# Graph attention with edge features, degree sort, residual and row normalisation

A Trainium2 kernel in raw Bass, and a series of changes to it. Each change is traced through the code, then its result is given.

The kernel runs in three stages, each with one instruction stream per engine ordered by explicit semaphores. `tables_stage` splits the source ids into low and high digits, counts them with one-hot matmuls into `ps_hist` and `ps_sign`, and builds the q table in SBUF and the k/v table in `kv_dram`. `sort_stage` walks 808 chunks of 512 edges, forms each edge's record from the k/v rows and the edge attributes, and scatters it to its sorted row of `rec_dram`; `flag` selects a window branch or a general gather branch. `attend_stage` takes 98 blocks of 128 nodes, gathers 56 records per node, with passes of 16 more where `more` asks for them, applies a softmax with its maximum and sums the messages. The rows of `y` are then centred, scaled and stored in seven groups of 14 blocks.

## The inputs

The reference program's inputs, by name, type and shape:

~~~text
x: float32 [12500, 64]
src: int32 [412500]
dst: int32 [412500]
edge_attr_18: float32 [412500, 18]
L0_gnn_qkv_w: float32 [64, 128]
L0_gnn_qkv_b: float32 [128]
L0_gnn_k_rpe_w: float32 [18, 32]
L0_gnn_k_rpe_b: float32 [32]
L0_gnn_q_rpe_w: float32 [18, 32]
L0_gnn_q_rpe_b: float32 [32]
L0_gnn_v_rpe_w: float32 [18, 64]
L0_gnn_v_rpe_b: float32 [64]
~~~

## The kernel

This version passes the check below. Parts that the changes do not touch are left out, as marked.

~~~python
import math
from contextlib import ExitStack
import numpy as np
import concourse.bass as bass
from concourse import mybir
F32 = mybir.dt.float32
BF16 = mybir.dt.bfloat16
I16 = mybir.dt.int16
I32 = mybir.dt.int32
ALU = mybir.AluOpType
ACT = mybir.ActivationFunctionType
AX = mybir.AxisListType
P = 128
N, E = 12500, 412500
DIM, H, D = 64, 4, 8
DH, VD = H * D, DIM // H
ATTR = 18
NB = math.ceil(N / P)
NN = NB * P
CT = 4
CE = CT * P
NU = 8
NS = 4
NCH = math.ceil(E / (CE * NU)) * NU
EP = NCH * CE
NT = NCH * CT
KV = DH + DIM
REC = KV + H
K0, V0 = H, H + DH
ROW = 104
WP = 101
WG = NCH // WP
WIN = 32
K_ROWS = WIN + ATTR + 1
FEAT = KV + DH
BIG = 1.0e30
S0 = 56
SP = 16
SUM = 4
RB = 4
GN = 14
SX = 16
RROWS = EP + S0 + SX
XG = 7
# ... lines 45 to 47 left out
def gnn_kernel(nc, x, xT, src_lin, src_tiles, dst_lin, dst_tiles, attr, qkv_w, qkv_b, k_rpe_w, k_rpe_b,
               q_rpe_w, q_rpe_b, v_rpe_w, v_rpe_b, out):
    id_dram = nc.dram_tensor("id_dram", (NCH, 3, CE), I16, kind="Internal").ap()
    win_dram = nc.dram_tensor("win_dram", (NCH,), I32, kind="Internal").ap()
    over_dram = nc.dram_tensor("over_dram", (NCH,), F32, kind="Internal").ap()
    kv_dram = nc.dram_tensor("kv_dram", (NN, KV), F32, kind="Internal").ap()
    rec_dram = nc.dram_tensor("rec_dram", (RROWS, ROW), F32, kind="Internal").ap()
    with ExitStack() as keep:
        def kept(name, shape, dt=F32):
            return keep.enter_context(nc.sbuf_tensor(name, shape, dt))
        T = dict(
            iota_row=kept("iota_row", [P, P], BF16),
            iota_f=kept("iota_f", [P, P]),
# ... lines 61 to 73 left out
        T["lo_f"] = digits.enter_context(nc.sbuf_tensor("lo_f", [P, NT], F32))
        T["hi_f"] = digits.enter_context(nc.sbuf_tensor("hi_f", [P, NT], F32))
        T["src_f"] = digits.enter_context(nc.sbuf_tensor("src_f", [P, NT], F32))
# ... lines 77 to 82 left out
def tables_stage(nc, T, xT, src_lin, src_tiles, dst_lin, qkv_w, qkv_b, k_rpe_w, k_rpe_b,
# ... lines 84 to 87 left out
    base, deg, w_attr = (T[k] for k in ("base", "deg", "w_attr"))
    win_row, flag = T["win_row"], T["flag"]
    GT, PAIRS, NG = 16, 8, 2
    SIGNS = 6
    HPAIRS = (GT - SIGNS) // 2
    GROUPS = NT // GT
    HEAD = XG * GT
    NXG = NB // XG
    with ExitStack() as ctx:
        def sb(name, shape, dt=F32):
            return ctx.enter_context(nc.sbuf_tensor(name, shape, dt))
        def sem(name):
            return ctx.enter_context(nc.semaphore(name))
# ... lines 101 to 124 left out
        signs = sb("signs", [P, NB + 1])
        zeros = sb("zeros", [P, P], BF16)
        w_qkv = sb("w_qkv", [DIM + 1, 2 * DH + DIM])
        xt = [sb(f"xt{i}", [DIM + 1, XG * P]) for i in range(2)]
        spare = T["y"][:, :, :].rearrange("p b f -> p (b f)")
        kvt = [spare[:, i * XG * KV:(i + 1) * XG * KV].rearrange("p (b f) -> p b f", b=XG) for i in range(2)]
        tail = sb("tail", [S0 + SX, ROW])
        ps_hist = ctx.enter_context(nc.psum_tensor("ps_hist", [P, 512], F32))
        ps_sign = ctx.enter_context(nc.psum_tensor("ps_sign", [P, 512], F32))
        ps_half = ctx.enter_context(nc.psum_tensor("ps_half", [P, 512], F32))
        ps_row = ctx.enter_context(nc.psum_tensor("ps_row", [P, 512], F32))
        ps_x = [ctx.enter_context(nc.psum_tensor(f"ps_x{i}", [P, 8, P], F32)) for i in range(2)]
        src_in, srcl_in, dst_in = sem("src_in"), sem("srcl_in"), sem("dst_in")
        w_zero, w_in, wq_in, x_ones = sem("w_zero"), sem("w_in"), sem("wq_in"), sem("x_ones")
        iotas, consts, diag = sem("iotas"), sem("consts"), sem("diag")
        steps = sem("steps")
        lo_made, lo_out = sem("lo_made"), sem("lo_out")
        loc_made, loc_out = sem("loc_made"), sem("loc_out")
        win_made, win_out, win_in, flag_made = sem("win_made"), sem("win_out"), sem("win_in"), sem("flag_made")
        narrowed, widened, src_wide, src_first = sem("narrowed"), sem("widened"), sem("src_wide"), sem("src_first")
        one_rows, tallied = sem("one_rows"), sem("tallied")
        half_made, half_copied, hi_signs = sem("half_made"), sem("half_copied"), sem("hi_signs")
        sums_made, rows_summed = sem("sums_made"), sem("rows_summed")
        tail_zero, tail_out = sem("tail_zero"), sem("tail_out")
        x_in = [sem(f"x_in{i}") for i in range(2)]
        x_done, q_read = sem("x_done"), sem("q_read")
        kv_made = sem("kv_made")
        kv_out = [sem(f"kv_out{i}") for i in range(2)]
        n_w = 6
        row_parts = ((0, WP // 32 * 32), (WP // 32 * 32, WP))
        block = ctx.enter_context(nc.Block())
        @block.sync
        def _(sp):
            for c0, c1, arrived in ((0, HEAD, src_first), (HEAD, NT, src_in)):
                sp.dma_start(src_i[:, c0:c1], src_tiles[:, c0:c1]).then_inc(arrived, 16)
            sp.dma_start(w_qkv[0:DIM, :], qkv_w).then_inc(wq_in, 16)
            sp.dma_start(w_qkv[DIM:DIM + 1, :], row_of(qkv_b)).then_inc(wq_in, 16)
            sp.wait_ge(x_ones, 2)
            for i in range(2):
                sp.dma_start(xt[i][0:DIM, :], xT[:, i * XG * P:(i + 1) * XG * P]).then_inc(x_in[i], 16)
            for linear, rows, arrived in ((dst_lin, dst_l, dst_in), (src_lin, srcl_i, srcl_in)):
                linear = linear.rearrange("(p g e) -> p g e", p=WP, g=WG)
                for p0, p1 in row_parts:
                    sp.dma_start(rows[p0:p1, :, :], linear[p0:p1, :, :]).then_inc(arrived, 16)
            sp.wait_ge(w_zero, 1)
            for c, w, b in ((0, k_rpe_w, k_rpe_b), (DH, v_rpe_w, v_rpe_b), (KV, q_rpe_w, q_rpe_b)):
                n = w.shape[1]
                sp.dma_start(w_attr[WIN:WIN + ATTR, c:c + n], w).then_inc(w_in, 16)
                sp.dma_start(w_attr[K_ROWS - 1:K_ROWS, c:c + n], row_of(b)).then_inc(w_in, 16)
            sp.wait_ge(win_made, 2)
            sp.dma_start(win_dram.rearrange("(p g) -> p g", p=WP), win_i[:, :]).then_inc(win_out, 16)
            sp.dma_start(over_dram.rearrange("(p g) -> p g", p=WP), over[:, :]).then_inc(win_out, 16)
            sp.wait_ge(loc_made, WG)
            ids = id_dram.rearrange("(p g) k e -> p g k e", p=WP)
# ... lines 179 to 187 left out
            sp.wait_ge(tail_zero, 1)
            sp.dma_start(rec_dram[EP:RROWS, :], tail[:, :]).then_inc(tail_out, 16)
            def table_out(g, i):
                sp.wait_ge(kv_made, g + 1)
                sp.dma_start(kv_dram[bass.ds(g * XG * P, XG * P), :].rearrange("(b p) f -> p b f", p=P),
                             kvt[i][:, :, :]).then_inc(kv_out[i], 16)
            with sp.Fori(0, NXG // 2 - 1) as it:
                for i in range(2):
                    sp.wait_ge(x_done, 2 * it + i + 1)
                    sp.dma_start(xt[i][0:DIM, :], xT[:, bass.ds((2 * it + 2 + i) * XG * P, XG * P)]).then_inc(x_in[i], 16)
                    table_out(2 * it + i, i)
            for i in range(2):
# ... lines 200 to 208 left out
        def _(pool):
            pool.iota(iota_i[:, :], pattern=[[1, P]], base=0, channel_multiplier=0).then_inc(iotas, 1)
            pool.iota(iota_pi[:, :], pattern=[[0, 1]], base=0, channel_multiplier=1).then_inc(iotas, 1)
            pool.memset(ident[:, :], 0.0).then_inc(diag, 1)
            pool.memset(later[:, :], 1.0).then_inc(diag, 1)
            pool.wait_ge(diag, 2)
            pool.affine_select(out=ident[:, :], in_=ident[:, :], compare_op=ALU.not_equal, fill=1.0,
                               base=0, pattern=[[-1, P]], channel_multiplier=1).then_inc(diag, 1)
            pool.affine_select(out=later[:, :], in_=later[:, :], compare_op=ALU.is_gt, fill=0.0,
                               base=0, pattern=[[1, P]], channel_multiplier=-1).then_inc(diag, 1)
            pool.memset(tail[:, :], 0.0).then_inc(tail_zero, 1)
            pool.wait_ge(src_first, 16)
            pool.wait_ge(src_in, 16)
            pool.tensor_copy(src_f[:, :], src_i[:, :]).then_inc(src_wide, 1)
            pool.wait_ge(src_wide, 1)
            pool.wait_ge(diag, 4)
        @block.vector
        def _(dve):
            n = 0
            def step(ins):
                nonlocal n
                n += 1
                ins.then_inc(steps, 1)
                dve.wait_ge(steps, n)
            dve.memset(xt[0][DIM:DIM + 1, :], 1.0).then_inc(x_ones, 1)
            dve.memset(xt[1][DIM:DIM + 1, :], 1.0).then_inc(x_ones, 1)
            dve.memset(w_attr[:, :], 0.0).then_inc(w_zero, 1)
            dve.memset(zeros[:, :], 0.0).then_inc(consts, 1)
            dve.memset(ones[:, :], 1.0).then_inc(consts, 1)
            dve.wait_ge(iotas, 2)
            dve.tensor_copy(iota_row[:, :], iota_i[:, :]).then_inc(consts, 1)
            dve.tensor_copy(iota_f[:, :], iota_i[:, :]).then_inc(consts, 1)
            dve.tensor_copy(iota_p[:, :], iota_pi[:, :]).then_inc(consts, 1)
            dve.wait_ge(consts, 5)
            dve.tensor_single_scalar(cols_half[:, :], iota_f[:, 0:NB + 1], -0.5, ALU.add).then_inc(half_made, 1)
            step(dve.tensor_copy(value[:, :, :], iota_row[:, :].unsqueeze(2).broadcast_to((P, P, 2))))
            def digits(part, c0, c1):
                dve.wait_ge(src_in if part else src_first, 16)
                step(dve.tensor_single_scalar(dig_i[:, c0:c1], src_i[:, c0:c1], P - 1, ALU.bitwise_and))
                dve.tensor_copy(lo_w[:, c0:c1], dig_i[:, c0:c1]).then_inc(narrowed, 1)
                dve.wait_ge(narrowed, 2 * part + 1)
                step(dve.tensor_single_scalar(dig_i[:, c0:c1], src_i[:, c0:c1], 7, ALU.arith_shift_right))
                dve.tensor_copy(hi_w[:, c0:c1], dig_i[:, c0:c1]).then_inc(narrowed, 1)
                dve.wait_ge(narrowed, 2 * part + 2)
            def one_hots(g, i):
                def tiles(t, pairs, n):
                    return t[:, bass.ds(GT * g, 2 * pairs)].rearrange("p (k a t) -> p k a t", a=1, t=2).broadcast_to((P, pairs, n, 2))
                dve.wait_ge(tallied, g + 1)
                dve.tensor_tensor(h_lo[i][:, :, :, :], value[:, :, :].unsqueeze(1).broadcast_to((P, PAIRS, P, 2)), tiles(lo_w, PAIRS, P),
                                  ALU.is_equal)
                dve.tensor_tensor(h_hi[i][:, :, :, :], value[:, 0:NB, :].unsqueeze(1).broadcast_to((P, HPAIRS, NB, 2)), tiles(hi_w, HPAIRS, NB),
                                  ALU.is_equal).then_inc(one_rows, 1)
            FIRST = 12
            digits(0, 0, HEAD)
            with dve.Fori(0, HEAD // GT // NG) as it:
                for i in range(NG):
                    one_hots(NG * it + i, i)
            digits(1, HEAD, NT)
            with dve.Fori(HEAD // GT // NG, FIRST // NG) as it:
                for i in range(NG):
                    one_hots(NG * it + i, i)
            dve.wait_ge(dst_in, 32)
            step(dve.tensor_reduce(win_f[:, :], dst_l[:, :, :], AX.X, ALU.min))
            step(dve.tensor_single_scalar(win_f[:, :], win_f[:, :], float(NN - WIN), ALU.min))
            step(dve.tensor_reduce(over[:, :], dst_l[:, :, :], AX.X, ALU.max))
            step(dve.tensor_single_scalar(over[:, :], over[:, :], float(N - 1), ALU.min))
            dve.tensor_copy(win_i[:, :], win_f[:, :]).then_inc(win_made, 1)
            dve.tensor_sub(over[:, :], over[:, :], win_f[:, :]).then_inc(win_made, 1)
            for g in range(WG):
                dve.tensor_scalar(dst_loc[:, g, :], dst_l[:, g, :], win_f[:, g:g + 1], None,
                                  ALU.subtract).then_inc(loc_made, 1)
            dve.wait_ge(srcl_in, 32)
# ... lines 281 to 291 left out
            for g in range(GROUPS - NG, GROUPS):
                one_hots(g, g % NG)
            dve.wait_ge(tallied, NG + GROUPS)
            step(dve.tensor_copy(signs[:, :], ps_sign[:, 0:NB + 1]))
            step(dve.tensor_sub(signs[:, 0:NB], signs[:, 0:NB], signs[:, 1:NB + 1]))
# ... lines 297 to 302 left out
            step(dve.tensor_copy(row_base[:, :], ps_row[:, 0:1]))
            step(dve.tensor_sub(incl[:, NB - 1:NB], incl[:, NB - 1:NB], deg[:, NB - 1:NB]))
            step(dve.tensor_scalar(base[:, :], incl[:, :], row_base[:, 0:1], None, ALU.add))
            dve.wait_ge(loc_made, WG)
            dve.wait_ge(flag_made, 1)
            dve.wait_ge(lo_made, 2)
            dve.wait_ge(narrowed, 4)
        @block.tensor
        def _(pe):
            pe.sem_inc(tallied, NG)
            pe.wait_ge(consts, 5)
            for ps in (ps_hist, ps_sign):
                nc.tensor.matmul(ps[:, 0:NB + 1], zeros[:, :], zeros[:, 0:NB + 1], start=True, stop=False,
                                 skip_group_check=True)
            def tally(g, i):
                pe.wait_ge(one_rows, g + 1)
                for k in range(GT - SIGNS):
                    nc.tensor.matmul(ps_hist[:, 0:NB], h_lo[i][:, k // 2, :, k % 2], h_hi[i][:, k // 2, :, k % 2],
                                     start=False, stop=False, skip_group_check=True)
                pe.wait_ge(hi_signs, g + 1)
                for k in range(GT - SIGNS, GT):
                    last = nc.tensor.matmul(ps_sign[:, 0:NB + 1], h_lo[i][:, k // 2, :, k % 2], s_hi[i][:, k - (GT - SIGNS), :],
                                            start=False, stop=False, skip_group_check=True)
                last.then_inc(tallied, 1)
            pe.wait_ge(wq_in, 32)
            with pe.Fori(0, NXG // 2) as it:
                for i in range(2):
                    for b in range(XG):
                        tally(2 * XG * it + XG * i + b, (XG * i + b) % NG)
                        if b == 0:
                            pe.wait_ge(x_in[i], 16 * it + 16)
                            pe.wait_ge(q_read, 2 * it + i + 1)
                        last = nc.tensor.matmul(ps_x[i][:, b, :], xt[i][:, b * P:(b + 1) * P], w_qkv[:, :],
                                                start=True, stop=True)
                    last.then_inc(x_done, 1)
            with pe.Fori(NB // NG, GROUPS // NG) as it:
                for i in range(NG):
                    tally(NG * it + i, i)
            pe.wait_ge(sums_made, 1)
            pe.wait_ge(diag, 4)
            nc.tensor.matmul(ps_row[:, 0:1], later[:, :], incl[:, NB - 1:NB], start=True,
                             stop=True).then_inc(rows_summed, 1)
        @block.scalar
        def _(act):
            act.sem_inc(q_read, 2)
            for i in range(2):
                act.sem_inc(kv_out[i], 16)
            act.wait_ge(half_made, 1)
            act.activation(ps_half[:, 0:NB + 1], cols_half[:, :], ACT.Copy).then_inc(half_copied, 1)
            act.wait_ge(narrowed, 2)
            act.activation(hi_f[:, 0:HEAD], hi_w[:, 0:HEAD], ACT.Copy).then_inc(widened, 1)
            act.wait_ge(half_copied, 1)
            act.wait_ge(widened, 1)
            def higher(g, i):
                act.wait_ge(tallied, g + 1)
                for k in range(SIGNS):
                    last = act.activation(s_hi[i][:, k, :], ps_half[:, 0:NB + 1], ACT.Sign, scale=-1.0,
                                          bias=hi_f[:, bass.ds(GT * g + GT - SIGNS + k, 1)])
                last.then_inc(hi_signs, 1)
            def tables(xg, i, turn):
                act.wait_ge(x_done, xg + 1)
                act.wait_ge(kv_out[i], 16 * turn + 16)
                act.activation(kvt[i][:, :, :], ps_x[i][:, 0:XG, DH:DH + KV], ACT.Copy).then_inc(kv_made, 1)
                act.activation(q_tab[:, bass.ds(xg * XG, XG), :], ps_x[i][:, 0:XG, 0:DH], ACT.Copy,
                               scale=float(D) ** -0.5).then_inc(q_read, 1)
            def groups_of(xg, i, turn, before):
                for b in range(XG):
                    higher(XG * xg + b, (XG * i + b) % NG)
                    if b == 1 and before:
                        tables(xg - 1, (i - 1) % 2, turn + (i - 1) // 2)
            groups_of(0, 0, 0, False)
            act.wait_ge(narrowed, 4)
            act.activation(hi_f[:, HEAD:NT], hi_w[:, HEAD:NT], ACT.Copy).then_inc(widened, 1)
            act.activation(lo_f[:, :], lo_w[:, :], ACT.Copy).then_inc(widened, 1)
            act.wait_ge(widened, 3)
            with act.Fori(0, NXG // 2 - 1) as it:
                groups_of(2 * it + 1, 1, it, True)
                groups_of(2 * it + 2, 0, it + 1, True)
            groups_of(NXG - 1, 1, NXG // 2 - 1, True)
            with act.Fori(NB // NG, NB // NG + 1) as it:
                for i in range(NG):
# ... lines 384 to 388 left out
def sort_stage(nc, T, x, attr, dst_tiles, id_dram, kv_dram, rec_dram):
# ... lines 390 to 392 left out
    with ExitStack() as ctx:
        def sb(name, shape, dt=F32):
            return ctx.enter_context(nc.sbuf_tensor(name, shape, dt))
        def sem(name):
            return ctx.enter_context(nc.semaphore(name))
# ... lines 398 to 409 left out
        more_dram = nc.dram_tensor("more_dram", (NB,), I32, kind="Internal").ap()
# ... lines 411 to 423 left out
        def pb(name, shape):
            return ctx.enter_context(nc.psum_tensor(name, shape, F32))
        ps_const = ctx.enter_context(nc.psum_tensor("ps_const", [P, 8, P], BF16))
# ... lines 427 to 442 left out
        LOADS = {False: 16 * 3, True: 16 * 2}
        HEAD = 2 * NU
        def steps(eng, step, head=True):
            for u in range(HEAD if head else 0):
                step(u, u % NU, u // NU)
            with eng.Fori(HEAD // NU, NCH // NU - 1) as it:
                for j in range(NU):
                    step(NU * it + j, j, it)
            for u in range(NCH - NU, NCH):
                step(u, u % NU, u // NU)
# ... lines 453 to 458 left out
        def load_loop(sp, general):
            if general:
                sp.dma_start(dst_i[:, :], dst_tiles).then_inc(dst_in, 16)
            def step(u, j, turn):
                if starts(u, NU):
                    sp.wait_ge(slots_set[j], 2)
                else:
                    sp.wait_ge(ranked, u - NU + 1)
                    sp.wait_ge(feats, u - NU + 1)
                at_u = bass.ds(u, 1)
                sp.dma_start(edge_in[j][WIN:WIN + ATTR, :].rearrange("a (j e) -> a j e", j=CT),
                             attr[at_u, :, :].rearrange("u (j a) e -> a (u j) e", j=CT)).then_inc(loaded[j], 16)
                sp.dma_start(ids_b[j][:, :, :], id_dram[at_u, :, :].partition_broadcast(P).rearrange("p a k e -> p (a k) e")).then_inc(loaded[j], 16)
                if not general:
                    w = sp.value_load(win_row[0:1, at_u], min_val=0, max_val=NN - WIN)
                    sp.dma_start(w_in[j][0:WIN, 0:KV], kv_dram[bass.ds(w, WIN), :]).then_inc(loaded[j], 16)
            steps(sp, step)
        def send_loop(pool, general):
# ... lines 477 to 482 left out
            def send(u, j):
                pool.wait_ge(filled, u + 1)
                pool.wait_ge(totalled, u + 1)
                pool.sem_inc(units_sent, 1)
                for m in range(CT):
                    pool.indirect_dma_start(rec_dram[:, :], bass.IndirectOffsetOnAxis(place_i[j][:, m:m + 1], 0),
                                            recs[j][:, m, 0:ROW], None).then_inc(scattered[j], 16)
            def step(u, j, turn):
                if general:
                    if not starts(u, NS):
                        pool.wait_ge(feats, u - NS + 1)
                    gather(u, j, turn)
                if not starts(u, LAG):
                    send(u - LAG, slot(j, turn, LAG)[0])
            LAG = 4
# ... lines 498 to 500 left out
            for j in range(NU):
                pool.wait_ge(scattered[j], 16 * CT * (NCH // NU))
        def vector_loop(dve, general):
            def at_dst(u, j):
# ... lines 505 to 547 left out
            def step(u, j, turn):
                at = lambda back: slot(j, turn, back)[0]
                if not ends(u, -2):
                    picks(u - 2, at(2))
                total(u - 3, at(3))
                if not ends(u, 2):
                    ranks(u + 2, *slot(j, turn, -2))
                if not ends(u, -2):
                    place(u - 2, at(2))
                if not ends(u, 2):
                    prepare(u + 2, at(-2))
# ... lines 559 to 589 left out
            def step(u, j, turn):
                pe.wait_ge(hots_made, u + 1)
                pe.wait_ge(table_ready, u + 1)
                for m in range(CT):
                    last = nc.tensor.matmul(ps_cnt[:, 0:NB], lo_hot[j][:, m, :], hi_hot[j][:, m, :], start=False, stop=False,
                                            skip_group_check=True)
                last.then_inc(counted, 1)
                pe.wait_ge(lo_hotT_made, u + 1)
                if not starts(u, NS):
                    pe.wait_ge(placed, u - NS + 1)
                elif u == 1:
                    pe.wait_ge(more_steps, 1)
                for m in range(CT):
                    last = nc.tensor.matmul(ps_look[j % NS][:, m, 0:NB], lo_hotT[j % NS][:, P * m:P * (m + 1)], free_rec[j % 2][:, :],
                                            start=True, stop=True)
                last.then_inc(looked, 1)
                pe.wait_ge(loaded[j], LOADS[general] * turn + LOADS[general])
                if general:
                    pe.wait_ge(kv_got[j], 16 * CT * turn + 16 * CT)
                else:
                    pe.wait_ge(dst_hotT_made, u + 1)
                if not starts(u, 2):
                    pe.wait_ge(kv_copied, u - 1)
                for m in range(CT):
                    tile = slice(P * m, P * (m + 1))
                    if general:
                        nc.tensor.matmul(ps_feat[j % 2][:, m, :], edge_in[j][WIN:K_ROWS, tile], w_in[j][WIN:K_ROWS, :],
                                         start=True, stop=False)
                        last = nc.tensor.matmul(ps_feat[j % 2][:, m, 0:KV], ident[:, :], kvg[j % NS][:, m, :], start=False, stop=True)
                    else:
                        last = nc.tensor.matmul(ps_feat[j % 2][:, m, :], edge_in[j][0:K_ROWS, tile], w_in[j][0:K_ROWS, :],
                                                start=True, stop=True)
                last.then_inc(feats, 1)
            steps(pe, step)
        def scalar_loop(act, general):
# ... lines 625 to 629 left out
            def offsets(u, j, turn):
# ... lines 631 to 634 left out
                if not general:
                    act.activation(edge_in[j][0:WIN, :], ids_b[j][0:WIN, 2, :], ACT.Abs, bias=minus_p[0:WIN, 0:1]).then_inc(dst_off, 1)
            def turned(u, j):
                act.wait_ge(lo_off, u + 1)
                act.activation(lo_hotT[j % NS][:, :], lo_hotT[j % NS][:, :], ACT.Relu, scale=-1.0, bias=one[:, 0:1]).then_inc(lo_hotT_made, 1)
                if not general:
                    act.wait_ge(dst_off, u + 1)
                    act.activation(edge_in[j][0:WIN, :], edge_in[j][0:WIN, :], ACT.Relu, scale=-1.0,
                                   bias=one[0:WIN, 0:1]).then_inc(dst_hotT_made, 1)
            def step(u, j, turn):
                ahead, ahead_turn = slot(j, turn, -2)
                soon = starts(u, 3)
                if not ends(u, 2) and not soon:
                    offsets(u + 2, ahead, ahead_turn)
                act.wait_ge(counted, u + 1)
                act.activation(free_rec[(j + 1) % 2][:, :], ps_cnt[:, 0:NB], ACT.Copy).then_inc(table_ready, 1)
                if soon:
                    records(u, j, turn)
                    offsets(u + 2, ahead, ahead_turn)
                if not ends(u, 2):
                    turned(u + 2, ahead)
                if not starts(u, 4):
                    before, before_turn = slot(j, turn, 1)
                    records(u - 1, before, before_turn)
# ... lines 659 to 662 left out
            records(NCH - 1, (NCH - 1) % NU, NCH // NU - 1)
        def both_ways(eng, loop):
            general = eng.value_load(flag[0:1, 0:1], min_val=0, max_val=1)
            with eng.If(general < 1):
# ... lines 667 to 671 left out
        def _(sp):
            both_ways(sp, load_loop)
            sp.wait_ge(more_made, 1)
            sp.dma_start(more_dram.rearrange("(b a) -> b a", a=1), more_i[:, :]).then_inc(more_out, 16)
            sp.dma_start(y[:, :, :], x.rearrange("(b p) f -> p b f", p=P)).then_inc(last_in, 16)
            sp.wait_ge(more_out, 16)
            sp.dma_start(more[:, :], row_of(more_dram)).then_inc(last_in, 16)
            sp.wait_ge(last_in, 32)
        @block.gpsimd
        def _(pool):
            for c in range(1, NU):
                pool.memset(edge_in[c][WIN:WIN + 32, :], 1.0).then_inc(slots_set[c], 1)
                pool.wait_ge(slots_set[c], 1)
                pool.tensor_copy(w_in[c][:, :], w_attr[:, :]).then_inc(slots_set[c], 1)
                pool.wait_ge(slots_set[c], 2)
            both_ways(pool, send_loop)
        @block.vector
        def _(dve):
            dve.memset(edge_in[0][WIN:WIN + 32, :], 1.0).then_inc(slots_set[0], 1)
            dve.tensor_copy(w_in[0][:, :], w_attr[:, :]).then_inc(slots_set[0], 1)
            dve.tensor_scalar(minus_p[:, :], iota_p[:, :], -1.0, None, ALU.mult).then_inc(biases, 1)
            dve.memset(one[:, :], 1.0).then_inc(biases, 1)
            dve.tensor_copy(ident_b[:, :], ident[:, :]).then_inc(const_in, 1)
            dve.memset(ones_b[:, :], 1.0).then_inc(const_in, 1)
            dve.tensor_copy(number_b[:, :], iota_p[:, :].broadcast_to((P, P))).then_inc(const_in, 1)
            dve.tensor_copy(later_b[:, :], later[:, :]).then_inc(const_in, 1)
            dve.wait_ge(consts_up, 1)
            dve.wait_ge(deg_up, 1)
            dve.reduce_max(most[:, :], ps_look[1][0:NB, 0, :], AX.X).then_inc(more_steps, 1)
            dve.wait_ge(more_steps, 1)
            dve.tensor_scalar(most[:, :], most[:, :], float(SX - 1 - S0), 0.0, ALU.add, ALU.max).then_inc(more_steps, 1)
            dve.wait_ge(more_steps, 2)
            dve.tensor_copy(more_i[:, :], most[:, :]).then_inc(more_steps, 1)
            dve.wait_ge(more_steps, 3)
            dve.tensor_single_scalar(more_i[:, :], more_i[:, :], int(math.log2(SX)), ALU.arith_shift_right).then_inc(more_made, 1)
            both_ways(dve, vector_loop)
        @block.tensor
        def _(pe):
            nc.tensor.matmul(ps_cnt[:, 0:NB], ident[:, :], base[:, :], start=True, stop=False, skip_group_check=True)
            nc.tensor.transpose(ps_look[1][0:NB, 0, :], deg[:, :], ident[:, :]).then_inc(deg_up, 1)
            pe.wait_ge(const_in, 4)
            for k, turned in enumerate((number_b,) + (ones_b,) * (CT - 1) + (later_b,)):
                last = nc.tensor.transpose(ps_const[:, k, :], turned[:, :], ident_b[:, :])
            last.then_inc(consts_up, 1)
            both_ways(pe, tensor_loop)
        @block.scalar
        def _(act):
            act.activation(free_rec[0][:, :], base[:, :], ACT.Copy).then_inc(table_ready, 1)
            act.wait_ge(biases, 2)
            both_ways(act, scalar_loop)
def attend_stage(nc, T, rec_dram, out):
    iota_f, ident, q_tab, base, deg, y, more = (T[k] for k in ("iota_f", "ident", "q_tab", "base", "deg", "y", "more"))
    with ExitStack() as ctx:
        def sb(name, shape, dt=F32):
            return ctx.enter_context(nc.sbuf_tensor(name, shape, dt))
        def sem(name):
            return ctx.enter_context(nc.semaphore(name))
        def pb(name, shape):
            return ctx.enter_context(nc.psum_tensor(name, shape, F32))
        start_i = sb("start_i", [P, NB], I32)
        next_x = sb("next_x", [P, NB])
        left = sb("left", [P, NB])
        spread_out = sb("spread_out", [P, 2, DIM])
        idx = [sb(f"idx{i}", [P, 1], I32) for i in range(RB)]
        rec = [sb(f"rec{i}", [P, S0, ROW]) for i in range(RB)]
        neg = [sb(f"neg{i}", [P, H]) for i in range(RB)]
        den = [sb(f"den{i}", [P, H]) for i in range(RB)]
        qk = [sb(f"qk_s{i}", [P, S0, DH]) for i in range(2)]
        msg = [sb(f"msg{i}", [P, S0, DIM]) for i in range(2)]
        beyond = [sb(f"beyond{i}", [P, S0]) for i in range(2)]
        past = [sb(f"past{i}", [P, S0]) for i in range(2)]
        known = [sb(f"known{i}", [P, H, S0]) for i in range(2)]
        prob_s = [sb(f"prob_s{i}", [P, H, SP]) for i in range(2)]
        acc = [sb(f"acc{i}", [P, DIM]) for i in range(2)]
        idx_x = sb("idx_x", [P, 1], I32)
        rec_x = sb("rec_x", [P, SX, ROW])
        qk_x = sb("qk_x", [P, SX, DH])
        lg_x = sb("lg_x", [P, H, SX])
        past_x = sb("past_x", [P, SX])
        prob_x = sb("prob_x", [P, H, SX])
        msg_x = sb("msg_x", [P, SX, DIM])
        neg_x, fall, fall_e, den_x = (sb(k, [P, H]) for k in ("neg_x", "fall", "fall_e", "den_x"))
# ... lines 754 to 773 left out
        MORE = 16
        SH = (S0 - SP) // 2
        def steps(eng, step):
            for b in range(2):
                step(b, b, 0)
# ... lines 779 to 787 left out
        def by_head(t):
            return t.rearrange("p (h d) -> p h d", h=H)
        def further(eng, b, passes, one):
            m = eng.value_load(more[0:1, bass.ds(b, 1)], min_val=0, max_val=EP)
            with eng.If(m > 0):
                with eng.Fori(0, m):
                    one(eng.snap(passes))
                    eng.reg_add(passes, passes, 1)
        def count(eng, name):
            passes = eng.alloc_register(name)
            eng.reg_mov(passes, 0)
            return passes
        block = ctx.enter_context(nc.Block())
        @block.sync
        def _(sp):
            full = N // P
            for g in range(NB // GN):
                sp.wait_ge(normed, g + 1)
                b0, b1 = g * GN, min((g + 1) * GN, full)
                sp.dma_start(out[b0 * P:b1 * P, :].rearrange("(b p) f -> p b f", p=P), y[:, b0:b1, :]).then_inc(y_out, 16)
            sp.dma_start(out[full * P:N, :], y[0:N - full * P, full, :]).then_inc(y_out, 16)
            sp.wait_ge(y_out, 16 * (NB // GN + 1))
        @block.gpsimd
        def _(pool):
            def gather(r, b):
                pool.tensor_copy(idx[r][:, :], start_i[:, bass.ds(b, 1)]).then_inc(idx_made, 1)
                pool.wait_ge(idx_made, b + 1)
# ... lines 815 to 817 left out
            def edge_part(r, b, turn):
# ... lines 819 to 828 left out
                pool.tensor_tensor(known[i][:, :, :].rearrange("p h s -> p s h"), rec[r][:, :, 0:H],
                                   past[i][:, :].unsqueeze(2).broadcast_to((P, S0, H)), ALU.add).then_inc(known_made, 1)
            def add_on(b, j):
                r, i = j % RB, j % 2
# ... lines 833 to 837 left out
                pool.wait_ge(scaled, b + 1)
                pool.tensor_tensor(row, acc[i][:, :], row, ALU.add).then_inc(added, 1)
            def step(b, j, turn):
                r, i = j % RB, j % 2
                pool.wait_ge(prob_copied, b + 1)
                if not is_first(b, 2):
                    pool.wait_ge(summed, b - 1)
                products_of_values(pool, rec[r], prob_s[i][:, :, :], msg[i], S0 - SP, S0).then_inc(pool_spent, 1)
                if not is_last(b, 2):
                    edge_part((j + 2) % RB, b + 2, turn + (j + 2) // RB)
                if not is_first(b, 2):
                    further(pool, b - 2, passes, gather_more)
                    add_on(b - 2, j - 2)
                if not is_last(b, RB):
                    pool.wait_ge(dve_spent, b + 1)
                    pool.wait_ge(pool_spent, b + 1)
                    gather(r, b + RB)
# ... lines 855 to 871 left out
        def _(pe):
            def step(b, j, turn):
                i = j % 2
                pe.wait_ge(dve_spent, b + 1)
                pe.wait_ge(pool_spent, b + 1)
                for k in range(0, S0, SUM):
                    last = nc.tensor.matmul(ps_sum[i][:, 0:SUM, :], ident[:, :], msg[i][:, k:k + SUM, :], start=(k == 0),
                                            stop=(k + SUM == S0))
                last.then_inc(summed, 1)
            steps(pe, step)
        @block.vector
        def _(dve):
            n = 0
            def end(ins):
                nonlocal n
                n += 1
                ins.then_inc(ends, 1)
                dve.wait_ge(ends, n)
# ... lines 890 to 916 left out
            def sum_ops(b, j):
                r, i = j % RB, j % 2
                def gather_sums():
                    dve.wait_ge(summed, b + 1)
                    dve.wait_ge(added, b + 1)
                    dve.tensor_reduce(acc[i][:, :], ps_sum[i][:, 0:SUM, :].rearrange("p s f -> p f s"), AX.X,
                                      ALU.add).then_inc(whole, 1)
                def more():
                    further(dve, b, passes, lambda done: one_more(b, r, i, done))
                def invert():
                    dve.wait_ge(den_safe, b + 1)
                    dve.reciprocal(den[r][:, :], den[r][:, :]).then_inc(den_inv, 1)
                return gather_sums, more, invert
# ... lines 930 to 962 left out
            def step(b, j, turn):
                r, i = j % RB, j % 2
                nothing = lambda: None
                dot, total, edge, top = (nothing,) * 4 if is_last(b, 1) else logit_ops(b + 1, j + 1, turn + (j + 1) // RB)
                gather_sums, more, invert = (nothing,) * 3 if is_first(b, 2) else sum_ops(b - 2, j - 2)
                gather_sums()
                dot()
                more()
                dve.wait_ge(prob_copied, b + 1)
                products_of_values(dve, rec[r], ps_prob[i][:, :, 0:SH], msg[i], 0, SH)
                total()
                invert()
                products_of_values(dve, rec[r], ps_prob[i][:, :, SH:2 * SH], msg[i], SH, 2 * SH).then_inc(dve_spent, 1)
                edge()
                top()
            passes = count(dve, "dve_passes")
            for op in logit_ops(0, 0, 0):
                op()
            steps(dve, step)
            for b in range(NB - 2, NB):
                for op in sum_ops(b, b):
                    op()
            dve.wait_ge(added, NB + 2)
            dve.wait_ge(squared, NB)
            for g in range(NB // GN):
                rows = y[:, g * GN:(g + 1) * GN, :]
                dve.tensor_tensor(rows, rows, minus_mean[:, g * GN:(g + 1) * GN].unsqueeze(2).broadcast_to((P, GN, DIM)),
                                  ALU.add).then_inc(centred, 1)
            dve.wait_ge(rooted, 1)
            end(dve.reciprocal(rstd[:, :], rstd[:, :]))
            for g in range(NB // GN):
                rows = y[:, g * GN:(g + 1) * GN, :]
                dve.wait_ge(centred, g + 1)
                dve.tensor_tensor(rows, rows, rstd[:, g * GN:(g + 1) * GN].unsqueeze(2).broadcast_to((P, GN, DIM)),
                                  ALU.mult).then_inc(normed, 1)
        @block.scalar
        def _(act):
            def query(b, j):
                if not is_first(b, 2):
                    act.wait_ge(qk_made, b - 1)
                act.activation(ps_q[j % 2][:, 0:DH], q_tab[:, bass.ds(b, 1), :].rearrange("p a f -> p (a f)"), ACT.Copy).then_inc(q_up, 1)
            def exps(p, logits, negated, total, done):
                for h in range(H):
# ... lines 1006 to 1008 left out
            def softmax(b, j):
                act.wait_ge(topped, b + 1)
                exps(ps_prob[j % 2][:, :, 0:S0], ps_lg[j % 2][:, :, 0:S0], neg[j % RB], den[j % RB], expd)
                act.wait_ge(expd, b + 1)
                act.activation(den[j % RB][:, :], den[j % RB][:, :], ACT.Identity, bias=tiny[:, 0:1]).then_inc(den_safe, 1)
                if not is_first(b, 2):
                    act.wait_ge(pool_spent, b - 1)
                act.activation(prob_s[j % 2][:, :, :], ps_prob[j % 2][:, :, S0 - SP:S0], ACT.Copy).then_inc(prob_copied, 1)
            def one_more(done):
                act.wait_ge(x_maxed, done + 1)
                act.activation(fall_e[:, :], fall[:, :], ACT.Exp)
                exps(prob_x, lg_x, neg_x, den_x, x_expd)
            def step(b, j, turn):
                if not is_last(b, 2):
                    query(b + 2, j + 2)
                if not is_first(b, 2):
                    further(act, b - 2, passes, one_more)
                if not is_last(b, 1):
                    softmax(b + 1, j + 1)
                if not is_first(b, 2):
                    statistics(b - 2)
            def statistics(b):
                row = y[:, bass.ds(b, 1), :].rearrange("p a f -> p (a f)")
                act.wait_ge(added, b + 3)
                act.activation(spread_out[:, 0, :], row, ACT.Copy, scale=-1.0 / DIM,
                               accum_out=minus_mean[:, bass.ds(b, 1)]).then_inc(averaged, 1)
                act.wait_ge(averaged, b + 1)
                act.activation(spread_out[:, 1, :], row, ACT.Square, bias=minus_mean[:, bass.ds(b, 1)],
                               accum_out=rstd[:, bass.ds(b, 1)]).then_inc(squared, 1)
            query(0, 0)
            query(1, 1)
            passes = count(act, "act_passes")
            act.wait_ge(eps_set, 2)
            softmax(0, 0)
            steps(act, step)
            for b in range(NB - 2, NB):
                further(act, b, passes, one_more)
                statistics(b)
            act.wait_ge(eps_set, 2)
            act.wait_ge(squared, NB)
            act.activation(rstd[:, :], rstd[:, :], ACT.Sqrt, bias=eps[:, 0:1], scale=1.0 / DIM).then_inc(rooted, 1)
def products_of_values(eng, rec, prob, msg, s0, s1):
    return eng.tensor_tensor(
        msg[:, s0:s1, :].rearrange("p s (h d) -> p s h d", h=H),
        rec[:, s0:s1, V0:REC].rearrange("p s (h d) -> p s h d", h=H),
        prob.rearrange("p h s -> p s h").unsqueeze(3).broadcast_to((P, s1 - s0, H, VD)), ALU.mult)
def kernel(x, src, dst, edge_attr_18, L0_gnn_qkv_w, L0_gnn_qkv_b, L0_gnn_k_rpe_w, L0_gnn_k_rpe_b,
# ... lines 1056 to 1077 left out
    for name, a in arrays.items():
        a = np.ascontiguousarray(a)
        feed[f"in_{name}"] = a
        args.append(nc.dram_tensor(f"in_{name}", a.shape, mybir.dt.from_np(a.dtype), kind="ExternalInput").ap())
    args.append(nc.dram_tensor("out_y", (N, DIM), F32, kind="ExternalOutput").ap())
# ... lines 1083 to 1086 left out
~~~

## The check

Each version is built for the chip and then run in the instruction-level simulator with its race detector on. The run must end, and the outputs must be finite and agree with the reference within bounds. A version can fail by a data race (a PSUM bank conflict among them), a semaphore race, a deadlock, NaN or inf, wrong values, a read of memory that it has not written, or a refusal by the build. The simulator fills memory that was never written with NaN and refuses most reads of bytes that still belong to an earlier tile.

## Change 1, to the kernel above

~~~diff
--- before.py
+++ after.py
@@ -797,15 +797,19 @@
             passes = eng.alloc_register(name)
             eng.reg_mov(passes, 0)
             return passes
+        EARLY = NB // GN - 1
+        def rows_out(eng, g):
+            full = N // P
+            eng.wait_ge(normed, g + 1)
+            b0, b1 = g * GN, min((g + 1) * GN, full)
+            eng.dma_start(out[b0 * P:b1 * P, :].rearrange("(b p) f -> p b f", p=P), y[:, b0:b1, :]).then_inc(y_out, 16)
+            if b1 == full:
+                eng.dma_start(out[full * P:N, :], y[0:N - full * P, full, :]).then_inc(y_out, 16)
         block = ctx.enter_context(nc.Block())
         @block.sync
         def _(sp):
-            full = N // P
-            for g in range(NB // GN):
-                sp.wait_ge(normed, g + 1)
-                b0, b1 = g * GN, min((g + 1) * GN, full)
-                sp.dma_start(out[b0 * P:b1 * P, :].rearrange("(b p) f -> p b f", p=P), y[:, b0:b1, :]).then_inc(y_out, 16)
-            sp.dma_start(out[full * P:N, :], y[0:N - full * P, full, :]).then_inc(y_out, 16)
+            for g in range(0, NB // GN, 2):
+                rows_out(sp, g)
             sp.wait_ge(y_out, 16 * (NB // GN + 1))
         @block.gpsimd
         def _(pool):
@@ -979,22 +983,34 @@
             for op in logit_ops(0, 0, 0):
                 op()
             steps(dve, step)
-            for b in range(NB - 2, NB):
-                for op in sum_ops(b, b):
-                    op()
-            dve.wait_ge(added, NB + 2)
-            dve.wait_ge(squared, NB)
-            for g in range(NB // GN):
+            def centre(g):
                 rows = y[:, g * GN:(g + 1) * GN, :]
                 dve.tensor_tensor(rows, rows, minus_mean[:, g * GN:(g + 1) * GN].unsqueeze(2).broadcast_to((P, GN, DIM)),
                                   ALU.add).then_inc(centred, 1)
-            dve.wait_ge(rooted, 1)
-            end(dve.reciprocal(rstd[:, :], rstd[:, :]))
-            for g in range(NB // GN):
+            def scale(g):
                 rows = y[:, g * GN:(g + 1) * GN, :]
                 dve.wait_ge(centred, g + 1)
                 dve.tensor_tensor(rows, rows, rstd[:, g * GN:(g + 1) * GN].unsqueeze(2).broadcast_to((P, GN, DIM)),
                                   ALU.mult).then_inc(normed, 1)
+            dve.wait_ge(squared, EARLY * GN)
+            centre(0)
+            centre(1)
+            for op in sum_ops(NB - 2, NB - 2):
+                op()
+            for g in range(2, EARLY):
+                centre(g)
+            for op in sum_ops(NB - 1, NB - 1):
+                op()
+            dve.wait_ge(rooted, 1)
+            end(dve.reciprocal(rstd[:, 0:EARLY * GN], rstd[:, 0:EARLY * GN]))
+            for g in range(EARLY):
+                scale(g)
+            dve.wait_ge(added, NB + 2)
+            dve.wait_ge(squared, NB)
+            centre(EARLY)
+            dve.wait_ge(rooted, 2)
+            end(dve.reciprocal(rstd[:, EARLY * GN:NB], rstd[:, EARLY * GN:NB]))
+            scale(EARLY)
         @block.scalar
         def _(act):
             def query(b, j):
@@ -1041,12 +1057,17 @@
             act.wait_ge(eps_set, 2)
             softmax(0, 0)
             steps(act, step)
+            def root(b0, b1):
+                act.wait_ge(squared, b1)
+                act.activation(rstd[:, b0:b1], rstd[:, b0:b1], ACT.Sqrt, bias=eps[:, 0:1], scale=1.0 / DIM).then_inc(rooted, 1)
             for b in range(NB - 2, NB):
                 further(act, b, passes, one_more)
+            root(0, EARLY * GN)
+            for b in range(NB - 2, NB):
                 statistics(b)
-            act.wait_ge(eps_set, 2)
-            act.wait_ge(squared, NB)
-            act.activation(rstd[:, :], rstd[:, :], ACT.Sqrt, bias=eps[:, 0:1], scale=1.0 / DIM).then_inc(rooted, 1)
+            root(EARLY * GN, NB)
+            for g in range(1, NB // GN, 2):
+                rows_out(act, g)
 def products_of_values(eng, rec, prob, msg, s0, s1):
     return eng.tensor_tensor(
         msg[:, s0:s1, :].rearrange("p s (h d) -> p s h d", h=H),
~~~

The change centres and scales the first `EARLY` row groups before the last blocks' statistics finish, splits the root in two, and shares the output DMAs between the sync and scalar queues. Two things are to be checked: whether `squared` at `EARLY * GN` orders every earlier access to the rows that `centre` rewrites, and whether the waits on `rooted`, `normed` and `y_out` are all met without a cycle.

`EARLY` is 6, so the early rows are blocks 0 to 83. `statistics(b)` waits for `added` at `b + 3`, reads row `b` in a Copy, waits for `averaged`, reads it again in a Square, and only then raises `squared`. The Trainium skill's TensorE page calls ScalarE strict FIFO, so `squared` at 84 closes all 84 rows and their `minus_mean` columns. The additions and statistics still open belong to blocks 84 to 97, disjoint from what `centre(0)` to `centre(5)` rewrite. `centre(EARLY)` waits for `added` at 100 and `squared` at 98.

The scalar engine runs both `further` calls before `root(0, EARLY * GN)`; the vector engine issues both `sum_ops` before `dve.wait_ge(rooted, 1)`, so neither holds the other. The second root needs `squared` at 98 and precedes the scalar queue's `rows_out`, whose highest wait is `normed` at 6, which `scale(5)` supplies after `rooted` 1. Sync issues groups 0, 2, 4, 6 and the remainder, scalar issues 1, 3, 5: eight DMAs bring `y_out` to the awaited 128.

Verdict: it passes the check.

Result: the version passed the check.

## Change 2, to the kernel above

~~~diff
--- before.py
+++ after.py
@@ -91,7 +91,6 @@
     SIGNS = 6
     HPAIRS = (GT - SIGNS) // 2
     GROUPS = NT // GT
-    HEAD = XG * GT
     NXG = NB // XG
     with ExitStack() as ctx:
         def sb(name, shape, dt=F32):
@@ -141,7 +140,7 @@
         lo_made, lo_out = sem("lo_made"), sem("lo_out")
         loc_made, loc_out = sem("loc_made"), sem("loc_out")
         win_made, win_out, win_in, flag_made = sem("win_made"), sem("win_out"), sem("win_in"), sem("flag_made")
-        narrowed, widened, src_wide, src_first = sem("narrowed"), sem("widened"), sem("src_wide"), sem("src_first")
+        narrowed, widened = sem("narrowed"), sem("widened")
         one_rows, tallied = sem("one_rows"), sem("tallied")
         half_made, half_copied, hi_signs = sem("half_made"), sem("half_copied"), sem("hi_signs")
         sums_made, rows_summed = sem("sums_made"), sem("rows_summed")
@@ -155,8 +154,7 @@
         block = ctx.enter_context(nc.Block())
         @block.sync
         def _(sp):
-            for c0, c1, arrived in ((0, HEAD, src_first), (HEAD, NT, src_in)):
-                sp.dma_start(src_i[:, c0:c1], src_tiles[:, c0:c1]).then_inc(arrived, 16)
+            sp.dma_start(src_i[:, :], src_tiles).then_inc(src_in, 16)
             sp.dma_start(w_qkv[0:DIM, :], qkv_w).then_inc(wq_in, 16)
             sp.dma_start(w_qkv[DIM:DIM + 1, :], row_of(qkv_b)).then_inc(wq_in, 16)
             sp.wait_ge(x_ones, 2)
@@ -217,10 +215,6 @@
             pool.affine_select(out=later[:, :], in_=later[:, :], compare_op=ALU.is_gt, fill=0.0,
                                base=0, pattern=[[1, P]], channel_multiplier=-1).then_inc(diag, 1)
             pool.memset(tail[:, :], 0.0).then_inc(tail_zero, 1)
-            pool.wait_ge(src_first, 16)
-            pool.wait_ge(src_in, 16)
-            pool.tensor_copy(src_f[:, :], src_i[:, :]).then_inc(src_wide, 1)
-            pool.wait_ge(src_wide, 1)
             pool.wait_ge(diag, 4)
         @block.vector
         def _(dve):
@@ -242,14 +236,14 @@
             dve.wait_ge(consts, 5)
             dve.tensor_single_scalar(cols_half[:, :], iota_f[:, 0:NB + 1], -0.5, ALU.add).then_inc(half_made, 1)
             step(dve.tensor_copy(value[:, :, :], iota_row[:, :].unsqueeze(2).broadcast_to((P, P, 2))))
-            def digits(part, c0, c1):
-                dve.wait_ge(src_in if part else src_first, 16)
-                step(dve.tensor_single_scalar(dig_i[:, c0:c1], src_i[:, c0:c1], P - 1, ALU.bitwise_and))
-                dve.tensor_copy(lo_w[:, c0:c1], dig_i[:, c0:c1]).then_inc(narrowed, 1)
-                dve.wait_ge(narrowed, 2 * part + 1)
-                step(dve.tensor_single_scalar(dig_i[:, c0:c1], src_i[:, c0:c1], 7, ALU.arith_shift_right))
-                dve.tensor_copy(hi_w[:, c0:c1], dig_i[:, c0:c1]).then_inc(narrowed, 1)
-                dve.wait_ge(narrowed, 2 * part + 2)
+            dve.wait_ge(src_in, 16)
+            step(dve.tensor_single_scalar(dig_i[:, :], src_i[:, :], P - 1, ALU.bitwise_and))
+            dve.tensor_copy(lo_w[:, :], dig_i[:, :]).then_inc(narrowed, 1)
+            dve.wait_ge(narrowed, 1)
+            step(dve.tensor_single_scalar(dig_i[:, :], src_i[:, :], 7, ALU.arith_shift_right))
+            dve.tensor_copy(hi_w[:, :], dig_i[:, :]).then_inc(narrowed, 1)
+            dve.wait_ge(narrowed, 2)
+            dve.tensor_copy(src_f[:, :], src_i[:, :]).then_inc(narrowed, 1)
             def one_hots(g, i):
                 def tiles(t, pairs, n):
                     return t[:, bass.ds(GT * g, 2 * pairs)].rearrange("p (k a t) -> p k a t", a=1, t=2).broadcast_to((P, pairs, n, 2))
@@ -259,19 +253,13 @@
                 dve.tensor_tensor(h_hi[i][:, :, :, :], value[:, 0:NB, :].unsqueeze(1).broadcast_to((P, HPAIRS, NB, 2)), tiles(hi_w, HPAIRS, NB),
                                   ALU.is_equal).then_inc(one_rows, 1)
             FIRST = 12
-            digits(0, 0, HEAD)
-            with dve.Fori(0, HEAD // GT // NG) as it:
-                for i in range(NG):
-                    one_hots(NG * it + i, i)
-            digits(1, HEAD, NT)
-            with dve.Fori(HEAD // GT // NG, FIRST // NG) as it:
+            with dve.Fori(0, FIRST // NG) as it:
                 for i in range(NG):
                     one_hots(NG * it + i, i)
             dve.wait_ge(dst_in, 32)
             step(dve.tensor_reduce(win_f[:, :], dst_l[:, :, :], AX.X, ALU.min))
             step(dve.tensor_single_scalar(win_f[:, :], win_f[:, :], float(NN - WIN), ALU.min))
             step(dve.tensor_reduce(over[:, :], dst_l[:, :, :], AX.X, ALU.max))
-            step(dve.tensor_single_scalar(over[:, :], over[:, :], float(N - 1), ALU.min))
             dve.tensor_copy(win_i[:, :], win_f[:, :]).then_inc(win_made, 1)
             dve.tensor_sub(over[:, :], over[:, :], win_f[:, :]).then_inc(win_made, 1)
             for g in range(WG):
@@ -306,7 +294,7 @@
             dve.wait_ge(loc_made, WG)
             dve.wait_ge(flag_made, 1)
             dve.wait_ge(lo_made, 2)
-            dve.wait_ge(narrowed, 4)
+            dve.wait_ge(narrowed, 3)
         @block.tensor
         def _(pe):
             pe.sem_inc(tallied, NG)
@@ -347,12 +335,13 @@
             act.sem_inc(q_read, 2)
             for i in range(2):
                 act.sem_inc(kv_out[i], 16)
+            act.wait_ge(narrowed, 2)
+            act.activation(lo_f[:, :], lo_w[:, :], ACT.Copy).then_inc(widened, 1)
+            act.activation(hi_f[:, :], hi_w[:, :], ACT.Copy).then_inc(widened, 1)
             act.wait_ge(half_made, 1)
             act.activation(ps_half[:, 0:NB + 1], cols_half[:, :], ACT.Copy).then_inc(half_copied, 1)
-            act.wait_ge(narrowed, 2)
-            act.activation(hi_f[:, 0:HEAD], hi_w[:, 0:HEAD], ACT.Copy).then_inc(widened, 1)
             act.wait_ge(half_copied, 1)
-            act.wait_ge(widened, 1)
+            act.wait_ge(widened, 2)
             def higher(g, i):
                 act.wait_ge(tallied, g + 1)
                 for k in range(SIGNS):
@@ -371,10 +360,6 @@
                     if b == 1 and before:
                         tables(xg - 1, (i - 1) % 2, turn + (i - 1) // 2)
             groups_of(0, 0, 0, False)
-            act.wait_ge(narrowed, 4)
-            act.activation(hi_f[:, HEAD:NT], hi_w[:, HEAD:NT], ACT.Copy).then_inc(widened, 1)
-            act.activation(lo_f[:, :], lo_w[:, :], ACT.Copy).then_inc(widened, 1)
-            act.wait_ge(widened, 3)
             with act.Fori(0, NXG // 2 - 1) as it:
                 groups_of(2 * it + 1, 1, it, True)
                 groups_of(2 * it + 2, 0, it + 1, True)
~~~

The change loads `src_i` in one DMA, splits digits over all columns at once, moves the `src_f` copy from gpsimd to vector, and removes the clamp of `over` to `N - 1`. Two things are to be checked: whether the new `narrowed` and `widened` counts cover every reader of `lo_w`, `hi_w`, `lo_f`, `hi_f` and `src_f`, and whether unclamped `over` still leads to a correct path.

The single load of `src_i` adds 16 to `src_in`, and the vector engine waits for 16. The `lo_w` copy raises `narrowed` to 1 and is awaited before `dig_i` is rewritten; the `hi_w` copy raises it to 2 and is awaited before `one_hots`. The scalar engine waits for 2, writes `lo_f` and `hi_f`, and passes `act.wait_ge(widened, 2)` before `higher` reads `hi_f`. The `src_f` copy is the third increment, and `dve.wait_ge(narrowed, 3)` closes the vector stream on it. All three, and `half_made`, are issued before the first `one_hots`, so no circle forms. `Fori(0, FIRST // NG)` makes six trips over groups 0 to 11.

The reduction into `over` is a `step`, so `tensor_sub` reads a finished maximum. Dropping a minimum can only raise `over`, so no chunk looks narrower than it is. `flag` selects a branch: the window one covers 32 rows, while the general one uses `edge_in[j][WIN:K_ROWS, tile]` and adds `kvg` through `ident` with `start=False`, independent of any window. Either branch forms complete features.

Verdict: it passes the check.

Result: the version passed the check.

## Change 3, on top of change 2

~~~diff
--- before.py
+++ after.py
@@ -27,10 +27,9 @@
 KV = DH + DIM
 REC = KV + H
 K0, V0 = H, H + DH
-ROW = 104
 WP = 101
 WG = NCH // WP
-WIN = 32
+WIN = 96
 K_ROWS = WIN + ATTR + 1
 FEAT = KV + DH
 BIG = 1.0e30
@@ -51,7 +50,7 @@
     win_dram = nc.dram_tensor("win_dram", (NCH,), I32, kind="Internal").ap()
     over_dram = nc.dram_tensor("over_dram", (NCH,), F32, kind="Internal").ap()
     kv_dram = nc.dram_tensor("kv_dram", (NN, KV), F32, kind="Internal").ap()
-    rec_dram = nc.dram_tensor("rec_dram", (RROWS, ROW), F32, kind="Internal").ap()
+    rec_dram = nc.dram_tensor("rec_dram", (RROWS, REC), F32, kind="Internal").ap()
     with ExitStack() as keep:
         def kept(name, shape, dt=F32):
             return keep.enter_context(nc.sbuf_tensor(name, shape, dt))
@@ -127,7 +126,7 @@
         xt = [sb(f"xt{i}", [DIM + 1, XG * P]) for i in range(2)]
         spare = T["y"][:, :, :].rearrange("p b f -> p (b f)")
         kvt = [spare[:, i * XG * KV:(i + 1) * XG * KV].rearrange("p (b f) -> p b f", b=XG) for i in range(2)]
-        tail = sb("tail", [S0 + SX, ROW])
+        tail = sb("tail", [S0 + SX, REC])
         ps_hist = ctx.enter_context(nc.psum_tensor("ps_hist", [P, 512], F32))
         ps_sign = ctx.enter_context(nc.psum_tensor("ps_sign", [P, 512], F32))
         ps_half = ctx.enter_context(nc.psum_tensor("ps_half", [P, 512], F32))
@@ -471,7 +470,7 @@
                 pool.sem_inc(units_sent, 1)
                 for m in range(CT):
                     pool.indirect_dma_start(rec_dram[:, :], bass.IndirectOffsetOnAxis(place_i[j][:, m:m + 1], 0),
-                                            recs[j][:, m, 0:ROW], None).then_inc(scattered[j], 16)
+                                            recs[j][:, m, 0:REC], None).then_inc(scattered[j], 16)
             def step(u, j, turn):
                 if general:
                     if not starts(u, NS):
@@ -718,7 +717,7 @@
         left = sb("left", [P, NB])
         spread_out = sb("spread_out", [P, 2, DIM])
         idx = [sb(f"idx{i}", [P, 1], I32) for i in range(RB)]
-        rec = [sb(f"rec{i}", [P, S0, ROW]) for i in range(RB)]
+        rec = [sb(f"rec{i}", [P, S0, REC]) for i in range(RB)]
         neg = [sb(f"neg{i}", [P, H]) for i in range(RB)]
         den = [sb(f"den{i}", [P, H]) for i in range(RB)]
         qk = [sb(f"qk_s{i}", [P, S0, DH]) for i in range(2)]
@@ -729,7 +728,7 @@
         prob_s = [sb(f"prob_s{i}", [P, H, SP]) for i in range(2)]
         acc = [sb(f"acc{i}", [P, DIM]) for i in range(2)]
         idx_x = sb("idx_x", [P, 1], I32)
-        rec_x = sb("rec_x", [P, SX, ROW])
+        rec_x = sb("rec_x", [P, SX, REC])
         qk_x = sb("qk_x", [P, SX, DH])
         lg_x = sb("lg_x", [P, H, SX])
         past_x = sb("past_x", [P, SX])
~~~

The change widens `WIN` from 32 to 96 and replaces the record width `ROW` by `REC` in `rec_dram`, `tail`, `rec`, `rec_x` and the scatter. Two things are to be checked: whether every writer and reader of a record uses the same `REC` pitch, and whether the partition ranges built from `WIN` and `K_ROWS` in `edge_in`, `w_in` and `w_attr` stay legal and fully written.

`REC` is 96 + 4 = 100. The printed uses of `ROW` are `rec_dram`, `tail`, the scatter's `recs[j][:, m, 0:ROW]`, `rec` and `rec_x`, and all five become `REC`. The scatter therefore fills every column of a 100-wide row, `tail` fills the last 72 rows at the same width, and the gather buffers hold records at that pitch. The printed readers use columns `0:H` and `V0:REC`, ending at 100, so record boundaries agree throughout.

`K_ROWS` becomes 96 + 18 + 1 = 115. `edge_in[c][WIN:WIN + 32, :]` is partitions 96 to 127, which ends at 128; attributes overwrite 96 to 113, and row 114 keeps the 1.0 that meets the bias row of `w_attr`. Rows 0 to 95 come from the Abs and Relu pair. `w_in` is copied from `w_attr`, zeroed before its weights arrive, and takes 96 rows of `kv_dram`; `win_f` is limited to 12448, so the window ends within 12544 rows. The general matmul starts at partition 96, a legal row-tile start in the Trainium skill's TensorE page, and uses 19 rows.

Verdict: it passes the check.

Result: the version passed the check.

## Change 4, on top of change 2

~~~diff
--- before.py
+++ after.py
@@ -260,6 +260,7 @@
             step(dve.tensor_reduce(win_f[:, :], dst_l[:, :, :], AX.X, ALU.min))
             step(dve.tensor_single_scalar(win_f[:, :], win_f[:, :], float(NN - WIN), ALU.min))
             step(dve.tensor_reduce(over[:, :], dst_l[:, :, :], AX.X, ALU.max))
+            step(dve.tensor_single_scalar(over[:, :], over[:, :], float(N - 1), ALU.min))
             dve.tensor_copy(win_i[:, :], win_f[:, :]).then_inc(win_made, 1)
             dve.tensor_sub(over[:, :], over[:, :], win_f[:, :]).then_inc(win_made, 1)
             for g in range(WG):
@@ -718,7 +719,7 @@
         left = sb("left", [P, NB])
         spread_out = sb("spread_out", [P, 2, DIM])
         idx = [sb(f"idx{i}", [P, 1], I32) for i in range(RB)]
-        rec = [sb(f"rec{i}", [P, S0, ROW]) for i in range(RB)]
+        rec = [sb(f"rec{i}", [P, S0, REC]) for i in range(RB)]
         neg = [sb(f"neg{i}", [P, H]) for i in range(RB)]
         den = [sb(f"den{i}", [P, H]) for i in range(RB)]
         qk = [sb(f"qk_s{i}", [P, S0, DH]) for i in range(2)]
~~~

The change restores the clamp of `over` to `N - 1` and allocates the `rec` buffers with `REC` columns per record, leaving `rec_dram` at `ROW`. Two things are to be checked: whether the clamp is ordered by `steps` between the reduction into `over` and the `tensor_sub`, and whether `gather` places each record of `rec_dram` at the start of its own row in `rec[r]`.

`step` adds 1 to `steps` and makes the vector engine wait for the new count. The maximum into `over` is a `step`, the restored clamp is the next, and `tensor_sub` follows both. The clamp reads a finished reduction and the subtraction reads a finished clamp, so this place holds.

`idx[r]` is `[P, 1]`: each partition has one start row for all `S0` = 56 records, which therefore follow each other in `rec_dram` as one run. That tensor and the scatter keep `ROW` = 104 elements per record. `rec[r]` now has 56 × 100 = 5600 elements per partition, so its row `s` begins at element 100·s of the run, while record `s` begins at 104·s. Only row 0 agrees. In row 1, columns `0:H` hold the last four columns of record 0, and record 1 starts at column 4. Records 54 and 55 begin at elements 5616 and 5720, beyond the run. `known_made`'s sum reads `rec[r][:, :, 0:H]` and `products_of_values` reads `V0:REC`, so logits and messages mix fields of different edges: written data, wrong sums.

Verdict: it gives wrong values.

Result: the version gave wrong values.

~~~text
output 0 (12500, 64): relative error 4.323e-01 (under 2e-2 is asked for); farthest at (5087, 60): -0.24156120419502258 for 2.971656322479248
~~~
